# A change to a kernel

A Trainium2 kernel in Tile. Each change is traced through the code before it is run; then its result is given, and at the end why.

## The inputs

From the reference program:

~~~python
kernel_name = 'mk_gnn_preln_d1_gnn_r16_673c24'
~~~

The reference program's inputs, by name, type and shape:

~~~text
x: float32 [1024, 512]
src: int32 [16384]
dst: int32 [16384]
L0_gnn_cond: float32 [16, 256, 512]
L0_gnn_bn_w: float32 [512]
L0_gnn_bn_b: float32 [512]
L0_gnn_gcn_in_w: float32 [512, 512]
L0_gnn_gcn_in_b: float32 [512]
L0_gnn_gcn_out_w: float32 [512, 512]
L0_gnn_gcn_out_b: float32 [512]
L0_gnn_Wq: float32 [4, 512, 512]
L0_gnn_Wk: float32 [4, 512, 512]
L0_gnn_Wv: float32 [4, 512, 512]
L0_gnn_Wo: float32 [4, 512, 512]
L0_gnn_ln2_w: float32 [4, 512]
L0_gnn_ln2_b: float32 [4, 512]
L0_gnn_ln3_w: float32 [4, 512]
L0_gnn_ln3_b: float32 [4, 512]
L0_gnn_geglu_w: float32 [4, 512, 4096]
L0_gnn_geglu_b: float32 [4, 4096]
L0_gnn_ffo_w: float32 [4, 2048, 512]
L0_gnn_ffo_b: float32 [4, 512]
~~~

## The kernel

This version passes the check below. Parts that the changes do not touch are left out, as marked.

~~~python
from contextlib import ExitStack, contextmanager, nullcontext
from itertools import islice
import concourse.bass as bass
import concourse.tile as tile
from concourse import mybir
from concourse.masks import make_identity
from concourse._compat import with_exitstack
F32 = mybir.dt.float32
F16 = mybir.dt.float16
BF16 = mybir.dt.bfloat16
F32R = mybir.dt.float32r
I32 = mybir.dt.int32
# ... lines 13 to 16 left out
P = 128
# ... lines 18 to 49 left out
):
    nc = tc.nc
    pin = tc.keep_in_program_order
# ... lines 53 to 55 left out
    L = Wq.shape[0]
# ... lines 57 to 59 left out
    NB = N // P
    KC = D // P
    HP = H // 2
    ET = E // P
    NPG = N // BS
    NG = NB
    R = DFF // D
    MB = M // P
    assert (D, DC, DH, NPG) == (512, 512, 64, 64) and M == 256
    const = ctx.enter_context(tc.tile_pool(name="const", bufs=1))
    slots = ctx.enter_context(tc.tile_pool(name="slots", bufs=35))
    work = ctx.enter_context(tc.tile_pool(name="work", bufs=10))
    hpool = ctx.enter_context(tc.tile_pool(name="hpool", bufs=1))
    rows = ctx.enter_context(tc.tile_pool(name="rows", bufs=1))
    small = ctx.enter_context(tc.tile_pool(name="small", bufs=4))
    dram = ctx.enter_context(tc.tile_pool(name="dram", bufs=1, space=bass.MemoryType.DRAM))
    psum = ctx.enter_context(tc.tile_pool(name="psum", bufs=8, space=bass.MemoryType.PSUM))
# ... lines 77 to 86 left out
    def in_order(engine):
        traced = nc.cur_bb.bb.instructions
        n = len(traced)
        before = next((i for i in reversed(traced) if i.engine == engine), None)
        yield
        for i in traced[n:]:
            if i.engine == engine:
                if before is not None:
                    tc.add_manual_dep(i, before.name, mybir.DependencyInfo(
                        mybir.DependencyClass.NoSync, mybir.DependencyReason.DATA))
                before = i
    @contextmanager
    def behind_traced(*engines):
        traced = nc.cur_bb.bb.instructions
        n = len(traced)
        last = {e: next(i for i in reversed(traced) if i.engine == e) for e in engines}
# ... lines 103 to 107 left out
    def expect_none(label):
        with behind_traced(mybir.EngineType.PE):
            tc.mark_branch_hint_location(label, "LikelyTaken", [mybir.EngineType.PE])
    def bank(name):
        return psum.tile([P, 512], F32, tag="bank", name=name)
    def t512(name, dtype=F32):
        return work.tile([P, 512], dtype, tag="t512", name=name)
    def slot(name):
        return slots.tile([P, 2, 512], F32, tag="slot", name=name)
    def slots_of(n, name):
        return [slot(f"{name}_{i}") for i in range(n)]
# ... lines 119 to 126 left out
    def share(wide):
        shared.close()
        pool = shared.enter_context(tc.tile_pool(name="shared", bufs=2 if wide else 3))
        share.columns, share.pool = 3 * D // 2 if wide else D, pool
    def three_halves(name):
        return share.pool.tile([P, share.columns], F32, tag="gs2", name=name)
    def load_row(vec, offset, name):
        t = three_halves(name)[:, :D]
# ... lines 135 to 178 left out
    def scaled(xts, mv, rstd, name, to=None):
        xns = []
        for i, xt in enumerate(xts):
            xn = to[i] if to else t512(f"xn_{name}_{i}")
            scaled.last = nc.vector.tensor_scalar(xn, xt, mv[:, 2 * i:2 * i + 1],
                                                  rstd[:, i:i + 1], OP.subtract, OP.mult)
            xns.append(xn)
        return xns
# ... lines 187 to 206 left out
    LN2W, LN2B, LN3W, LN3B = (i * L * KC for i in range(4))
# ... lines 208 to 212 left out
    cond_dram = dram.tile([NG, 3, 2, P, 1024], F32, name="cond_dram")
# ... lines 214 to 216 left out
    def turn_cond(g, by=(0, 1), each=lambda ins: ins):
        t = slots_of(2, f"ct_0_{g}")
        for i, ctile in enumerate(raw_conds.pop(g)):
            pt = four(transposed(ctile, f"cond_{g}_{i}", each))
            for k in range(2):
                to, of = t[k][:, :, i * P:(i + 1) * P], pt[:, 2 * k:2 * k + 2, :]
                if by[k]:
                    nc.vector.tensor_copy(to, of)
                else:
                    nc.scalar.copy(to, of)
# ... lines 227 to 236 left out
        of = cond[2 * g:2 * g + 2].rearrange("a m c -> (a m) c").bitcast(U16)
# ... lines 238 to 244 left out
    def join_cond(g):
        t = slots_of(2, f"ct_0_{g}")
        for k, of in enumerate(raw_conds.pop(g)):
# ... lines 248 to 251 left out
            else:
                nc.scalar.copy(to, planes)
        raw_x[0, g] = t
    def fetch_cond(g):
        if g in BY_QUEUE:
            raw_conds[g] = [t512(f"cq_{g}_{k}") for k in range(KC)]
# ... lines 258 to 260 left out
        elif g < NG:
            raw_conds[g] = [t512(f"cond_{g}_{i}") for i in range(2 * MB)]
# ... lines 263 to 272 left out
    def load_parts(l, g):
        if g < NG:
# ... lines 275 to 281 left out
    def left_parts(x, name, t=None, between=None, third_behind=None):
        parts = [slots_of(len(x), f"{n}_{name}") for n in ("ah", "al", "as")]
        for h, l, s, x in zip(*parts, x):
# ... lines 285 to 289 left out
            if t:
                with tc.issue_after(third_behind.ins) if third_behind else nullcontext():
# ... lines 292 to 313 left out
    def right_flow(x, name, to):
        h, l, s = (slot(f"{n}_{name}") for n in ("bh", "bl", "bs"))
# ... lines 316 to 324 left out
    def split_cond(g, behind=None):
        if g < NG:
            conds[g] = [[], [], []]
            for i, x in enumerate(raw_x.pop((0, g))):
                with tc.issue_after(behind.ins) if behind and i else nullcontext():
# ... lines 330 to 335 left out
    def plain(to, left, c, right, of=range(KC)):
# ... lines 337 to 339 left out
    class Twelve:
        def __init__(self, name, left, c, right, to, by):
            self.name, self.left, self.c, self.right = name, left, c, right
            self.to, self.by = to, by
        def multiply(self, which, start, stop):
            left, right = self.left[which], self.right[which]
            for k in range(KC):
                pin(nc.tensor.matmul(self.bank,
# ... lines 348 to 352 left out
        def begin(self):
# ... lines 354 to 357 left out
        def end(self):
            self.multiply(2, False, True)
            if self.by:
                nc.vector.tensor_copy(self.to(), self.bank)
            else:
                nc.scalar.copy(self.to(), self.bank)
    def staggered(units, beside):
        for i, u in enumerate(units):
            u.begin()
# ... lines 367 to 379 left out
    def keys(l, g, wk, n=0, by=(0, 1)):
        to = blocks_in(kTs, g, f"kT_{l}_{g}")
        return [Twelve(f"k_{l}_{g}_{c}", wk, c, conds[g], to(c), by[c % 2]) for c in range(n, KC)]
    def values(l, g, wv, n=0, by=(0, 1)):
        to = blocks_in(vs, g, f"v_{l}_{g}")
        return [Twelve(f"v_{l}_{g}_{c}", conds[g], c, wv, to(c), by[c % 2])
# ... lines 386 to 388 left out
    gp = graph.enter_context(tc.tile_pool(name="graph", bufs=1))
# ... lines 390 to 394 left out
    for nb in range(NB):
# ... lines 396 to 401 left out
    ids_f = slot("ids_f").rearrange("p a b -> p (a b)")
# ... lines 403 to 409 left out
    at = 0
    for vec in (ln2_w, ln2_b, ln3_w, ln3_b):
        nc.gpsimd.dma_start(prow[at:at + L * KC, :], vec.rearrange("l (k p) -> (l k) p", p=P))
        at += L * KC
    for vec in (bn_w, bn_b):
        nc.gpsimd.dma_start(prow[at:at + KC, :], vec.rearrange("(k p) -> k p", p=P))
        at += KC
# ... lines 417 to 463 left out
    nc.scalar.copy(edges_t, pe[:, :2 * P].rearrange("p (a b) -> p a b", a=2))
# ... lines 465 to 471 left out
    ids_made = nc.scalar.copy(ids, ids_f)
    (_, load_act, load_pe, load_dve, _), (unsorted,) = nc.values_load_multi_w_load_instructions(total_out, min_val=0,
                                                                   max_val=2 * P)
# ... lines 475 to 498 left out
    for nb, xn in enumerate(scaled(xb, mean, root, "x", xb)):
# ... lines 500 to 510 left out
    nc.scalar.copy(cols, pc[:, :n_cols])
    nc.scalar.copy(gcols, pg[:, :P])
# ... lines 513 to 551 left out
        for _ in project_steps(*args):
# ... lines 553 to 563 left out
    sums = slot("sums")
# ... lines 565 to 580 left out
    acc, counted = {}, {}
# ... lines 582 to 584 left out
    def count(t):
# ... lines 586 to 591 left out
        for j in touched(t):
# ... lines 593 to 605 left out
            if done:
                nc.scalar.copy(counts[j // 2][:, :, j % 2 * HALF:(j % 2 + 1) * HALF], to)
                counted[j] = t
        for j, when in list(counted.items()):
            if t - when >= 8:
                if j % 2:
                    degrees(j // 2, C[j // 2], t512(f"part_{j // 2}"))
                    save_counts(j // 2)
                del counted[j]
    def count_any():
# ... lines 616 to 620 left out
        to, key, keys_of = hall[:, 0, :ET], hall[:, 0, ET:2 * ET], hall[:, 0, 2 * ET:4 * ET]
# ... lines 622 to 626 left out
        for pair in range(NB // 2):
            for q in range(2):
                d, of = 2 * pair + q, keys_of[:, q * ET:(q + 1) * ET]
# ... lines 630 to 642 left out
            for q in range(2):
                d = 2 * pair + q
                for i in range(2):
                    nc.scalar.copy(whole[q][:, i, :], banks[2 * q + i])
# ... lines 647 to 649 left out
                nc.scalar.copy(C[d].bitcast(F32R), whole[q])
# ... lines 651 to 669 left out
    steps = (step for nb in range(NB)
             for step in project_steps(nb, h0T, w_in, "in",
                                       lambda nb, ph: nc.scalar.copy(hs_in[nb], ph)))
    turn_cond(1, (0, 0))
    begun = {n: slots_of(2, f"{n}_begun") for n in ("k0", "v0", "k1")}
    def begin(n, c, left, right):
        a = bank(f"begun_{n}_{c}")
        plain(a, left, c, right)
        nc.scalar.copy(begun[n][c // 2][:, c % 2, :], a)
    with tc.issue_after(shifted_last.ins):
        for c in range(2):
            begin("k0", c, raw_wk, raw_x[0, 0])
    with ExitStack() as behind:
        for begun_by in (scaled_last, shifted_last):
            behind.enter_context(tc.issue_after(begun_by.ins))
        for t in range(ET):
            if t % (ET // (NB * KC)) == 0:
                next(steps)
            count(t)
            if t % 10 == 4 and t // 10 < EARLY:
                turn_by_queue(t // 10, t512)
            if t == ET - 6:
                expect_none("stray")
        for _ in steps:
# ... lines 694 to 697 left out
        begin("k1", 0, raw_wk, raw_x[0, 1])
        first_v = bank("begun_v0")
        with tc.issue_after(load_dve.ins):
            for j in counted:
                if j % 2:
                    degrees(j // 2, C[j // 2], t512(f"part_{j // 2}"))
# ... lines 704 to 706 left out
        value_last = next(i for i in reversed(nc.cur_bb.bb.instructions)
                          if i.engine == mybir.EngineType.PE)
    last = small.tile([P, NB], F32, tag=f"rs_y{NB}", name="last_deg", bufs=4)[:, :1]
    nc.vector.tensor_copy(last, pdeg[:, NB - 1:NB])
    with tc.If(unsorted > 0, label="stray"):
        count_any()
        first = next(i for i in nc.cur_bb.bb.instructions if i.engine == mybir.EngineType.PE)
# ... lines 714 to 746 left out
                        nc.tensor.matmul(pas[d // 4][k][:, c0:c0 + P],
                                         part[s][:, k * P:(k + 1) * P], by_sources(left)[:, s, :],
                                         start=False, stop=False, skip_group_check=True)
    graph.close()
    parts_pool = graph.enter_context(tc.tile_pool(name="parts", bufs=NB))
    high_rows = [parts_pool.tile([P, 512], F32, tag="high", name=f"high_{nb}") for nb in range(NB)]
    parts_in = of_twelve_bits(high_rows), of_twelve_bits(rows_of("hs_low"))
    for nb in range(NB):
        own, hi = hs_in[nb], high_rows[nb]
        nc.scalar.mul(parts_in[0][nb], own, root[:, nb:nb + 1])
        nc.vector.scalar_tensor_tensor(parts_in[1][nb], own, root[:, nb:nb + 1], hi, OP.mult,
                                       OP.subtract)
        if nb == 0:
            nc.scalar.copy(begun["v0"][0][:, 0, :], first_v)
            rsqrt(last, "deg_last", to=root[:, NB - 1:NB])
    def into_h(d, pa):
        nc.vector.scalar_tensor_tensor(h[d], pa, root[:, d:d + 1], h[d], OP.mult, OP.add)
    def acc_tile(name):
        return accs.tile([P, 512], F32, tag="acc", name=name)
    def turn(xn, to_halves, c0, wcol, bcol, name, by=(0, 1), each=lambda ins: ins):
        pt = transposed(xn, name, each)
        for k in range(KC):
            to = to_halves[k // 2][:, k % 2, c0:c0 + P]
            of = pt[:, k * P:(k + 1) * P]
            w, b = cols[:, wcol + k:wcol + k + 1], cols[:, bcol + k:bcol + k + 1]
            if by[k % 2]:
                nc.vector.tensor_scalar(to, of, w, b, OP.mult, OP.add)
            else:
                nc.scalar.activation(to, of, AF.Identity, bias=b, scale=w)
    def planes_of(t):
# ... lines 777 to 784 stand in the diff
        planes = xn.bitcast(U16).rearrange("p (w k n) -> p w k n", w=2, n=P)
        for i, to in enumerate(to_halves):
            words = to.bitcast(U16)[:, :, 2 * c0:2 * (c0 + P)]
            copy(words.rearrange("p k (n w) -> p w k n", w=2), planes[:, :, 2 * i:2 * i + 2, :])
    def scale_columns(to_halves, wcol, bcol, by=(0, 1), at=slice(0, 4 * P)):
        for k in range(KC):
            to = to_halves[k // 2][:, k % 2, at]
            w, b = cols[:, wcol + k:wcol + k + 1], cols[:, bcol + k:bcol + k + 1]
            if by[k % 2]:
                nc.vector.tensor_scalar(to, to, w, b, OP.mult, OP.add)
            else:
                nc.scalar.activation(to, to, AF.Identity, bias=b, scale=w)
    class Across:
        def __init__(self, t, name):
            self.t, self.name, self.turned = t, name, None
        def send(self):
            self.turned, self.t = self.t, t512(f"pT_{self.name}")
            send_across(self.turned, self.t)
        def land(self):
            if self.turned is not None:
                nc.vector.tensor_copy(words_of(self.t), planes_of(self.turned))
    def scores(l, g, qT, kT, between=None):
        c0 = (g % 4) * P
        probs = {}
        banks = [bank(f"sc_{l}_{g}_{u}") for u in range(4)]
        for c2 in range(2):
            for a in range(2):
                for j in range(2):
                    pj = slice(j * DH, (j + 1) * DH)
                    for b in range(2):
                        pin(nc.tensor.matmul(
# ... lines 816 to 827 left out
        def soften(u):
            ps3 = banks[u].rearrange("p (a m) -> p a m", a=2)
            pr = t512(f"pr_{l}_{g}_{u}")
# ... lines 831 to 842 left out
        with in_order(mybir.EngineType.Activation):
# ... lines 844 to 850 left out
    def mix(l, g, probs, v, hooks, each=pin, by=(0, 1)):
        po = bank(f"po_{l}_{g}")
        def weigh(c2, pTs):
            for a in range(2):
                c = 2 * c2 + a
                for b in range(2):
                    for m in range(MB):
                        for j in range(2):
                            n0 = c * P + b * NPG
                            at = (a * MB + m) * P + b * NPG
                            each(nc.tensor.matmul(
                                po[j * DH:(j + 1) * DH, n0:n0 + NPG],
                                v[b][:, m, c * P + j * DH:c * P + (j + 1) * DH],
                                pTs[j][:, at:at + NPG],
                                start=(m == 0), stop=(m == MB - 1)))
        turned = [], []
        for u in range(4):
            pT = probs[u].t
            if probs[u].turned is None:
                pt, pT = transposed(pT, f"pr_{l}_{g}_{u}", each), t512(f"pT_{l}_{g}_{u}")
                if by[u % 2]:
                    nc.vector.tensor_copy(pT, pt)
                else:
                    nc.scalar.copy(pT, pt)
# ... lines 875 to 879 left out
        parts = high, low, third = [t512(f"o{n}_{l}_{g}") for n in "hls"]
# ... lines 881 to 888 left out
        for which, to in enumerate((y, y, x)):
# ... lines 890 to 899 left out
    def out_parts(l, wo):
        high = four_wide(f"oh_{l}")
        low = slots_of(2, f"ol_{l}")
        third = [acc_tile(f"os_{l}_{c}") for c in range(HP)]
# ... lines 904 to 919 left out
    def stage(x, to, name):
        t = three_halves(f"gs2_{name}")
# ... lines 922 to 927 left out
    def staged(l):
        def columns(c, n):
            return geglu_w[l][2 * n * P:2 * (n + 1) * P, c:c + M if c % DFF == 0 else c + P]
        def fetch(j):
            if j < 2:
                tiles = [acc_tile(f"gp_{l}_{j}_{n}") for n in range(2)]
# ... lines 934 to 936 left out
            else:
                tiles = [acc_tile(f"gx_{l}_{j}_{k}") for k in range(2)]
# ... lines 939 to 978 left out
    class HalfWeights:
# ... lines 980 to 982 left out
        def load(self, j):
            parts = slots_of(3, f"gp_{self.l}_{j}")
            for i, t in enumerate(parts):
                self.last = nc.sync.dma_start(self.tall(t),
                                              half_dram[j, :, :, i].rearrange("n p f -> p n f"))
            self.parts[j] = [self.tall(t) for t in parts]
        def tall(self, t):
            return flat(t).rearrange("p (k f) -> p k f", k=KC)
    class Half(Twelve):
        def __init__(self, name, left, c, right, emit):
            self.name, self.left, self.c, self.right, self.emit = name, left, c, right, emit
        def multiply(self, which, start, stop):
            for k in range(KC):
                right = self.right[k // 2][which]
                pin(nc.tensor.matmul(self.bank,
# ... lines 998 to 1005 left out
    def halves(l, half, weights, right, f):
        def of_column(c):
            cv = l * 2 * DFF // P + c
            gate = t512(f"gg_{l}_{half}_{c}")
# ... lines 1010 to 1017 left out
            return [Half(f"g{j}_{l}_{half}_{c}", weights.parts[j], c, right, emit)
# ... lines 1019 to 1024 left out
    def right_beside(name, x, h, s):
        low = slot(f"gl_{name}")
        nc.scalar.mul(h.bitcast(F32R), x, INWARD / TINY)
        less = [t512(f"gt_{name}_{k}") for k in range(2)]
        for k in range(2):
            nc.scalar.mul(less[k], h[:, k, :], TINY)
        for k in range(2):
            yield low
            pin(nc.vector.scalar_tensor_tensor(low.bitcast(F32R)[:, k, :], x[:, k, :], 1.0 / TINY,
                                               h[:, k, :], OP.mult, OP.subtract))
            pin(nc.gpsimd.tensor_tensor(s.bitcast(F32R)[:, k, :], low[:, k, :], less[k],
                                        OP.subtract))
    def split_left(x, h, l, s, t):
        yield pin(nc.scalar.mul(h.bitcast(F32R), x, INWARD * TINY))
        split_left.low = pin(nc.vector.scalar_tensor_tensor(l.bitcast(F32R), h, -1.0 / TINY, x,
                                                            OP.mult, OP.add))
        yield split_left.low
        for at in range(0, x.shape[-1], 512):
            h_at, l_at, s_at = (t[:, at:min(at + 512, x.shape[-1])] for t in (h, l, s.bitcast(F32R)))
            split_left.last = pin(t.tensor_tensor(s_at, h_at, l_at, OP.subtract))
# ... lines 1045 to 1047 left out
    class Chunk:
        def __init__(self, l, r, c):
            self.n, self.c = f"{l}_{r}_{c}", c
            self.cv = l * 2 * DFF // P + r * KC + c
            self.x = [flat(slot(f"gxa_{self.n}")), t512(f"gxb_{self.n}")]
# ... lines 1053 to 1060 left out
        def sums(self):
            a, b, last = (columns_of(x) for x in self.x)
            for to, x, y, op in ((a[:, 3], a[:, 2], b[:, 1], OP.add),
# ... lines 1064 to 1066 left out
                pin(nc.gpsimd.tensor_tensor(to, x, y, op))
        def split_steps(self, low, t):
            if low:
                last = three_halves(f"gs2_{self.n}")
                all_to = [[t512(f"g{n}b_{self.n}") for n in "hls"],
                          [last[:, i * M:(i + 1) * M] for i in range(3)]]
            else:
                all_to = [[flat(slot(f"g{n}a_{self.n}")) for n in "hls"]]
# ... lines 1075 to 1078 left out
            for flow in flows:
                next(flow)
            yield
            while flows:
                flow = flows.pop(0)
                if next(flow, None):
# ... lines 1085 to 1089 left out
        def multiply(self, i, which, to, start, stop):
            for k in range(2):
                pin(nc.tensor.matmul(to, self.part(i, which)[:, k, :],
# ... lines 1093 to 1095 left out
        def begin(self, i):
# ... lines 1097 to 1100 left out
        def scale(self, i):
            to = self.begin(i)
            pin(nc.scalar.mul(to, to, 1.0 + TINY))
        def scale_onto(self, i, term):
            to = self.banks.get(i)
            if to is None:
                to = self.begin(i)
            pin(nc.vector.scalar_tensor_tensor(to, to, 1.0 + TINY, term, OP.mult, OP.add))
# ... lines 1109 to 1112 left out
        def gate(self, to, of):
            cg = self.cv + DFF // P
            pin(nc.scalar.activation(to, of, AF.Gelu, bias=gcols[:, cg:cg + 1]))
# ... lines 1116 to 1118 left out
        def end_first(self):
            self.s1 = acc_tile(f"gs1_{self.n}")
            pin(nc.scalar.copy(self.s1, self.end(0)))
        def steps(self, sum_next, begun=False):
            n, bias = self.n, gcols[:, self.cv:self.cv + 1]
            def add(to, x, y):
                pin(nc.vector.tensor_tensor(to, x, y, OP.add))
# ... lines 1126 to 1133 left out
            u2, u3 = (acc_tile(f"g{x}_{n}") for x in ("u2", "u3"))
# ... lines 1135 to 1142 left out
            g1 = acc_tile(f"g1_{n}")
            if begun:
                self.begin(2)
# ... lines 1146 to 1153 left out
            g0 = acc_tile(f"g0_{n}")
# ... lines 1155 to 1158 left out
            pin(nc.vector.scalar_tensor_tensor(f0, a, bias, g0, OP.add, OP.mult))
            yield
            pin(nc.vector.scalar_tensor_tensor(f1, d, bias, g1, OP.add, OP.mult))
            self.f.store(self.c)
    class StagedChunk(Chunk):
        def __init__(self, l, c):
# ... lines 1165 to 1167 left out
            for i, t in enumerate(long):
                nc.sync.dma_start(self.blocks(flat(t)), self.home(slice(0, 4), i))
# ... lines 1170 to 1174 left out
        def load_rest(self):
            short = [t512(f"gb{i}_{self.n}") for i in range(3)]
            for i, t in enumerate(short):
                nc.sync.dma_start(self.blocks(t), self.home(slice(4, 6), i))
            end = three_halves(f"gs2_{self.n}")[:, :3 * M]
# ... lines 1180 to 1182 left out
    class Gated:
        def __init__(self, l, r):
            self.n, self.r, self.tiles = f"{l}_{r}", r, []
        def of(self, c):
            if c == len(self.tiles):
                self.tiles.append(slot(f"fT_{self.n}_{c}"))
# ... lines 1189 to 1193 left out
    class Output:
        def __init__(self, l):
            self.l, self.raw, self.f, self.raw_w, self.w, self.banks = l, {}, {}, {}, {}, {}
        def fetch(self, n):
            if n < 2 * UNITS:
                s, u = divmod(n, UNITS)
                self.raw[n] = slot(f"fr_{self.l}_{n}")
# ... lines 1201 to 1204 left out
        def fetch_w(self, u):
            if u < UNITS:
                self.raw_w[u] = slot(f"wff_{self.l}_{u}")
                nc.sync.dma_start(self.raw_w[u], ffo_w[self.l][2 * u * P:2 * (u + 1) * P, :].rearrange(
                    "(k p) f -> p k f", p=P))
        def split_w(self, u):
            x, name = self.raw_w.pop(u), f"wff_{self.l}_{u}"
            h, l, s = self.w[u] = [slot(f"{n}_{name}") for n in ("bh", "bl", "bs")]
            pin(nc.scalar.mul(twelve_bits(h), x, INWARD / TINY))
            yield
            for k in range(2):
                pin(nc.vector.scalar_tensor_tensor(
# ... lines 1217 to 1219 left out
                pin(nc.vector.scalar_tensor_tensor(
# ... lines 1221 to 1225 left out
        def products(self, n):
            s, u = divmod(n, UNITS)
            left, right = self.f.pop(n), self.w[u]
            for b in range(4):
# ... lines 1230 to 1232 left out
                for which, to in enumerate((y, y, x)):
                    if which:
                        yield
                    for k in range(2):
                        pin(nc.tensor.matmul(
# ... lines 1238 to 1245 left out
    class Rows:
        def __init__(self, l, half, x):
            self.x, self.n, self.parts = x, f"ln2_{l}_{half}", [[], [], []]
        def high(self, i):
            for n, part in zip("hls", self.parts):
                part.append(slot(f"b{n}_{self.n}_{i}"))
# ... lines 1252 to 1262 left out
    class QueryWeights:
# ... lines 1264 to 1269 left out
        def rest(self, i):
            for n, part in zip("ls", self.parts[1:]):
                part.append(slot(f"a{n}_wq_{self.l}_{i}"))
# ... lines 1273 to 1277 left out
    def queries(l, half, wq, rows, by):
        to = blocks_in(qTs, half, f"qT_{l}_{half}")
        return [Twelve(f"q_{l}_{half}_{c}", wq.parts, c, rows.parts, to(c), by[c % 2])
                for c in range(KC)]
    qTs = {}
    xns, wq = {}, None
# ... lines 1284 to 1293 left out
    def scale_first(half, root):
        blocks = range(4 * half, 4 * half + 4)
        xns.update(zip(blocks, scaled([h[nb] for nb in blocks], mv_first[half], root,
                                      f"ln2_0_{4 * half}")))
        scale_first.last = scaled.last
    def scaled_by_act(blocks, mv, root, name):
# ... lines 1300 to 1303 left out
        def scale(*which, to=None):
            for i in which or range(n):
                nb = blocks[i]
                xns[nb] = to[i] if to else t512(f"xn_{name}_{nb}")
                nc.scalar.activation(xns[nb], h[nb], AF.Identity, bias=less[:, i:i + 1],
# ... lines 1309 to 1321 left out
    def turn_first(l, blocks, by=((0, 1),)):
        for i, nb in enumerate(blocks):
            xn, c0 = xns.pop(nb), nb % 4 * P
            turn(xn, lnT[nb // 4], c0, LN2W + l * KC, LN2B + l * KC, f"ln2_{l}_{nb}",
                 by[i % len(by)], pin)
# ... lines 1327 to 1332 left out
    accs = ctx.enter_context(tc.tile_pool(name="accs", bufs=6))
    wos = ctx.enter_context(tc.tile_pool(name="wos", bufs=1))
    for n in range(EARLY, len(BY_QUEUE) * KC):
        turn_by_queue(n, acc_tile)
# ... lines 1337 to 1340 left out
    def load_counts():
        again = [t.bitcast(F32R).rearrange("p a b -> p (a b)") for t in slots_of(NB, "ce")]
        for to, of in zip(again, c_dram):
            nc.gpsimd.dma_start(to, of.rearrange("p d n -> p (d n)"))
        nc.sync.dma_start(dinv_dram.rearrange("n p -> p n"), dinv)
        row = [t512(f"dinv_{half}") for half in range(2)]
# ... lines 1347 to 1351 left out
    def load_base():
        pairs = slots_of(NB // 2, "base")
        for i, pair in enumerate(pairs):
            nc.sync.dma_start(pair, base_dram[2 * i:2 * i + 2].rearrange("n p d -> p n d"))
# ... lines 1356 to 1365 left out
    class RowsInTurn(dict):
        def __init__(self, name):
            self.name = name
        def take(self, nb):
            pair = slot(f"{self.name}_{nb // 2}")
            for i in range(2):
                self[nb // 2 * 2 + i] = pair[:, i, :]
# ... lines 1373 to 1382 left out
    for l in range(L):
# ... lines 1384 to 1386 left out
        if l:
            units = keys(l, 0, wk, by=(0, 0)) + values(l, 0, wv, by=(0, 0))
            units[0].to()
        else:
            root = deviations(mv_first[1], "ln2_0_4")
            for i in range(2):
                wq.high(i)
                with waiting_for(rsqrt.last, mybir.EngineType.Pool):
# ... lines 1395 to 1408 left out
        def join_some(copy, *blocks):
            for nb in blocks:
                join(xns.pop(nb), lnT[nb // 4], nb % 4 * P, copy)
        def join_first():
# ... lines 1413 to 1415 left out
            join_some(nc.scalar.copy, 0)
            norm_more()
        def scale_more(*which):
            to_scale[0](*which, to={i: acc_tile(f"xn_ln2_{l}_{half[1][i]}") for i in which})
        def send_more():
            for nb in half[1]:
                send_across(xns[nb], t512(f"pl_ln2_{l}_{nb}"))
        def join_more():
            lnT.append(slots_of(2, f"ln2T_{l}_1"))
            join_some(nc.scalar.copy, 4)
        def scale_turned(half):
            scale_columns(lnT[half], LN2W + l * KC, LN2B + l * KC)
# ... lines 1428 to 1440 left out
        if l:
            with in_order(mybir.EngineType.Activation), in_order(mybir.EngineType.DVE):
                staggered(units, {
                    0: join_first,
                    1: lambda: (join_some(nc.scalar.copy, 1),
# ... lines 1446 to 1452 left out
                staggered_queries(0, first_rows, {
                    0: lambda: (join_some(nc.scalar.copy, 5),
# ... lines 1455 to 1459 left out
        else:
            with in_order(mybir.EngineType.Activation), in_order(mybir.EngineType.DVE):
# ... lines 1462 to 1479 left out
        ln3T, ln3S, right = [], [], {}
        def take_ln3():
            ln3T.extend(slots_of(2, f"ln3T_{l}_{i}") for i in range(len(ln3T), 2))
            ln3S.extend(slots_of(3, f"ln3S_{l}"))
            right.update(zip((5, 6, 4, 3), (ln3S[1], ln3T[1][0], ln3S[0], ln3S[2])))
        def ln3_norm(*blocks, behind=None):
            with tc.issue_after(behind.ins) if behind else nullcontext():
                if blocks:
                    of = [h[nb] for nb in blocks]
                    name = f"ln3_{l}_{blocks[0]}"
                    xns.update(zip(blocks, scaled(of, *moments(of, name), name)))
        def ln3_turn(nb, by=(0, 1), each=lambda ins: ins):
            turn(xns.pop(nb), ln3T[nb // 4], nb % 4 * P, LN3W + l * KC, LN3B + l * KC,
                 f"ln3_{l}_{nb}", by, each)
        def ln3_sums(t, *blocks, third=nc.gpsimd):
            at = slice(blocks[0] % 4 * P, (blocks[-1] % 4 + 1) * P)
            b11, b12, b21, b22 = (ln3T[i][k][:, :, at] for k in range(2) for i in range(2))
            s0, s1, s2 = (x[:, :, at] for x in ln3S)
# ... lines 1498 to 1500 left out
        def ln3_last_sum(t, *blocks):
            at = slice(blocks[0] % 4 * P, (blocks[-1] % 4 + 1) * P)
            b12, b22 = (ln3T[1][k][:, :, at] for k in range(2))
# ... lines 1504 to 1508 left out
        fetched = {}
        def fetch_x(nb):
            if not fetched:
                with waiting_for(scores.last, mybir.EngineType.SP):
                    fetched["bias"] = load_row(gcn_out_b, 0, "bias_out")
            fetched[nb] = acc_tile(f"x_again_{nb}") if len(fetched) < 3 else three_halves(f"x_again_{nb}")
            nc.sync.dma_start(fetched[nb], x[nb * P:(nb + 1) * P, :])
        def base_of(nb):
            xt, bias_out, xn = fetched.pop(nb), fetched["bias"], t512(f"again_{nb}")
            nc.scalar.activation(xn, xt, AF.Relu, bias=x_shift[:, nb:nb + 1],
                                 scale=x_root[:, nb:nb + 1])
            nc.vector.tensor_tensor(xt, xt, bias_out, OP.add)
            nc.vector.tensor_tensor(xt, xt, xn, OP.add)
            nc.sync.dma_start(base_dram[nb], xt)
        ffb = []
        share(False)
        def add_bias(t, *blocks):
            if not ffb:
                with waiting_for(scores.last, mybir.EngineType.SP):
                    ffb.append(load_row(ffo_b, l * D, f"ffb_{l}"))
            for nb in blocks:
                t.tensor_tensor(h[nb], h[nb], ffb[0], OP.add)
        mv_kept = mv_first[0]
        def scale_kept():
            root = deviations(mv_kept, f"ln3_{l}_0")
            return scaled_by_act(range(4), mv_kept, root, f"ln3_{l}")
        kept_steps = []
        def turn_kept():
            scale = scale_kept()
            yield
# ... lines 1539 to 1548 stand in the diff
                next(kept_steps[0])
        def join_kept(*blocks, copy=nc.vector.tensor_copy):
            if not ln3T:
                ln3T.append(slots_of(2, f"ln3T_{l}_0"))
            for nb in blocks:
                join(xns.pop(nb), ln3T[nb // 4], nb % 4 * P, copy)
        def ln3_norm_by_act(*blocks):
            name = f"ln3_{l}_{blocks[0]}"
            mv, root = moments([h[nb] for nb in blocks], name)
            scale = scaled_by_act(blocks, mv, root, name)
            return lambda: scale(to=[acc_tile(f"xn_{name}_{nb}") for nb in blocks])
        def nothing():
            pass
        ends = []
        staging = staged(l)
        items = dict(EARLY_ITEMS if l == 0 else LATE_ITEMS)
        def stage_some(*place):
            with behind_traced(mybir.EngineType.DVE, mybir.EngineType.Activation):
                for _ in range(items.pop(place, 0)):
                    next(staging)
        for g in range(NG - 2):
            if not g:
                probs = scores(l, g, qT, kTs.pop(g))
                for u in range(4 if l else 2):
                    probs[u].send()
            wo_flow = out_parts(l, wo) if not g else iter(())
            wo = next(wo_flow, wo)
            for nb in BASES.get((l, g), ()):
                fetch_x(nb)
            k = keys(l, g + 1, wk, 1 if l == 0 and g == 0 else 0)
            for i, u in enumerate(k):
                u.begin()
                if not i:
                    for end in ends:
                        end()
                if i > 1:
                    k[i - 2].end()
                if i < 3:
                    probs[i].land()
# ... lines 1588 to 1594 stand in the diff
            k[-2].end()
            if l == g == 0:
                next(wo_flow)
            else:
                for _ in wo_flow:
                    pass
            if l:
                load_parts(l, g + 2)
            v = values(l, g + 1, wv)
            oT = mix(l, g, probs, vs.pop(g), (k[-1].end, v[0].begin), by=(0, 0 if l == g == 0 else 1))
            if l == g == 0:
                next(wo_flow)
            probs = scores(l, g + 1, qT, kTs.pop(g + 1), v[1].begin)
            if l == g == 0:
                with tc.issue_after(scores.second.ins):
                    for _ in wo_flow:
                        pass
            with tc.issue_after(scores.last.ins):
                oT = oT()
            for nb in BASES.get((l, g), ()):
                with tc.issue_after(scores.last.ins), \
                        waiting_for(scores.last, mybir.EngineType.Activation):
                    base_of(nb)
            if l == 0:
                fetch_cond(g + 3)
# ... lines 1620 to 1639 stand in the diff
            v[2].end()
# ... lines 1641 to 1654 stand in the diff
            if g == NG - 3:
                add_bias(nc.vector, *range(4))
        assert not items and next(staging, None) is None
        g = NG - 2
        last = l == L - 1
        f_first = Gated(l, 0)
        Chunk.rights = {}
        chunks = [(r, c) for r in range(1, R) for c in range(KC)]
        ready = []
        def load():
            if chunks:
                ready.append(Chunk(l, *chunks.pop(0)))
        def sum_chunk(n):
            if n < len(ready):
                ready[n].sums()
        def begin_split(n, low, t=nc.gpsimd):
            flow = ready[n].split_steps(low, t) if n < len(ready) else iter(())
            next(flow, None)
            return flow
        rights = {}
        def split_right(i, x, at=None, pool=False):
            if i not in rights:
                rights[i] = slots_of(3, f"gr_{l}_{i}")
            h, low, third = rights[i]
            pieces = [slice(0, 2)] if at else [slice(0, 1), slice(1, 2)]
            at = at or slice(0, 512)
            nc.scalar.mul(twelve_bits(h)[:, :, at], x[:, :, at], INWARD / TINY)
            for k in pieces:
                nc.vector.scalar_tensor_tensor(twelve_bits(low)[:, k, at], x[:, k, at], 1.0 / TINY,
                                               h[:, k, at], OP.mult, OP.subtract)
            yield
            for k in pieces:
                if pool:
                    more = t512(f"gt_{l}_{i}_{k.start}")[:, None, :]
                    nc.scalar.mul(more, h[:, k, at], TINY)
                    nc.gpsimd.tensor_tensor(twelve_bits(third)[:, k, at], low[:, k, at], more,
                                            OP.subtract)
                else:
                    nc.vector.scalar_tensor_tensor(twelve_bits(third)[:, k, at], h[:, k, at], -TINY,
                                                   low[:, k, at], OP.mult, OP.add)
        def split_early(i):
            for _ in split_right(i, ln3T[0][i]):
                pass
        def send_turned(normalise):
            normalise()
            for nb in (NG - 4, NG - 3):
                with tc.issue_after(weights.last.ins):
                    send_across(xns[nb], t512(f"pl_ln3_{l}_{nb}"))
            next(early, None)
        def split_late(at):
            flows = [split_right(i, x, at) for i, x in late]
            for _ in range(2):
                for flow in flows:
                    next(flow, None)
        take_ln3()
        weights = HalfWeights(l)
        with in_order(mybir.EngineType.DVE):
            k = keys(l, g + 1, wk, by=(0, 0))
# ... lines 1713 to 1764 stand in the diff
        g = NG - 1
        lnT = None
        Chunk.rights.update(rights)
        late = (7, ln3T[1][0]), (2, ln3T[1][1])
        half_0 = halves(l, 0, weights, [rights[i] for i in (0, 1)], f_first)
        half_1 = halves(l, 1, weights, [rights.setdefault(i, slots_of(3, f"gr_{l}_{i}"))
                                        for i, block in late], f_first)
        with in_order(mybir.EngineType.DVE):
# ... lines 1773 to 1780 stand in the diff
                add_bias(nc.vector, g - 3, g - 2)
# ... lines 1782 to 1793 stand in the diff
            for _ in attn_out(l, g, oT, wo, pin):
                pass
            moments_into(mv_last[:, 2:], [h[g]], f"ln3_{l}_{g}")
            xns.update(zip((g - 1, g), scaled([h[g - 1], h[g]], mv_last,
                                              deviations(mv_last, f"ln3_{l}_{g}"), f"ln3_{l}_{g}")))
            units[1].begin()
            units[0].end()
            ln3_sums(nc.vector, g - 3, g - 2)
            share(True)
            ffb.clear()
            with tc.issue_after(scores.last.ins):
                ffb.append(load_row(ffo_b, l * D, f"ffb_again_{l}"))
            ready[0].load_rest()
            units[2].begin()
            units[1].end()
            units[3].begin()
            ln3_turn(g - 1, (1, 1), pin)
            ln3_turn(g, (0, 0), pin)
            split_late(slice(2 * P, 4 * P))
            units[2].end()
            ready[0].begin_first()
            units[3].end()
            ready[0].begin(1)
            ln3_sums(nc.vector, g - 1, g, third=nc.vector)
            ln3_last_sum(nc.gpsimd, g - 3, g - 2)
            ln3_last_sum(nc.gpsimd, g - 1, g)
        Chunk.rights[2] = rights[2]
        def right_alone(name, x, h, s):
            low = slot(f"gl_{name}")
            for k in range(2):
                nc.scalar.mul(h.bitcast(F32R)[:, k, :], x[:, k, :], INWARD / TINY)
            for k in range(2):
                yield low
                pin(nc.vector.scalar_tensor_tensor(low.bitcast(F32R)[:, k, :], x[:, k, :], 1.0 / TINY,
                                                   h[:, k, :], OP.mult, OP.subtract))
                pin(nc.vector.scalar_tensor_tensor(s.bitcast(F32R)[:, k, :], h[:, k, :], -TINY,
                                                   low[:, k, :], OP.mult, OP.add))
        def late_parts():
            for i in LATE:
# ... lines 1833 to 1836 left out
                else:
                    high, mid = slot(f"gr_{name}"), slot(f"gs_{name}")
                flow = (right_alone if i in ALONE else right_beside)(name, x, high, mid)
                Chunk.rights[i] = high, next(flow), mid
# ... lines 1841 to 1844 left out
        def fill(n=1):
            for _ in range(n):
                next(parts, None)
        units = half_1(0) + half_1(1)
        units[0].begin()
        ready[0].end_first()
        fill(3)
        units[1].begin()
        units[0].end()
        with behind_traced(mybir.EngineType.Activation):
            fill(3)
        ready.append(StagedChunk(l, PLAIN + 1))
        units[2].begin()
        units[1].end()
        fill(1)
        units[3].begin()
        units[2].end()
        first_flow = ready[0].steps(lambda: None, True)
        for _ in range(2):
            next(first_flow)
        units[3].end()
        fill(1)
        load()
        def split_rest(short, behind=None):
            long = begin_split(0, False)
            next(long, None)
            with waiting_for(behind or split_left.low, mybir.EngineType.Pool):
# ... lines 1872 to 1876 left out
        before, short = None, iter(())
        for r in range(R):
            f = Gated(l, r) if r else f_first
            for c in range(0 if r else PLAIN, KC):
# ... lines 1881 to 1890 left out
                if before:
                    next(flow)
                if 0 < n < 8:
                    next(ahead)
                for _ in islice(short, 2):
                    pass
                if before:
                    next(flow)
                the_last = (r, c) == (R - 1, KC - 1)
                if before and r:
                    if not the_last:
                        split_rest(short)
                    load()
                for _ in parts:
                    pass
                if the_last:
                    with in_order(mybir.EngineType.Activation), in_order(mybir.EngineType.DVE), \
                            in_order(mybir.EngineType.Pool):
                        output.split(0, nc.gpsimd, lambda: split_rest(short, left_parts.low))
                    output.fetch(1)
                for step in range(3):
                    if before:
                        next(before, None)
                    next(flow)
                    if before and not r and step == 0:
                        split_rest(short)
                        load()
                    if step == 2 and not before:
                        with in_order(mybir.EngineType.DVE):
                            add_bias(nc.vector, NG - 2, NG - 1)
                    if step == 1 and not before:
                        ready[0].load_rest()
                        sum_chunk(1)
                        load()
# ... lines 1925 to 1929 left out
                if n == 0:
                    next(ahead)
        output.fetch_w(2)
        next(before)
        first_unit = output.products(0)
        for _ in range(2):
            next(first_unit)
        for _ in before:
# ... lines 1938 to 1956 left out
        else:
# ... lines 1958 to 1971 left out
            def send_first():
                for nb in half[0]:
                    send_across(xns[nb], t512(f"pl_ln2_{l + 1}_{nb}"))
# ... lines 1975 to 1984 left out
        with in_order(mybir.EngineType.DVE):
            for n in range(2 * UNITS):
# ... lines 1987 to 1989 left out
                for _ in range(5):
                    next(ahead, None)
                for _ in output.products(n) if n else first_unit:
                    pass
                beside.get(n, nothing)()
            if not last:
# ... lines 1996 to 1999 left out
                next(more_wv)
    shared.close()
    for nb in range(4, 8):
# ... lines 2003 to 2012 left out
    with tc.If(unsorted > 0, label="left"):
        add_left_turned(slot("left_out"), hs_out, pas)
# ... lines 2015 to 2025 left out
    for nb in range(NB):
        of, at = turned[nb // 4], slice(nb % 4 * P, (nb % 4 + 1) * P)
        y, x = bank(f"py_{nb}"), bank(f"px_{nb}")
        for which, to in enumerate((y, y, x)):
            for k in range(KC):
                nc.tensor.matmul(to, twelve_bits(of[which][k // 2])[:, k % 2, at],
# ... lines 2032 to 2068 left out
~~~

## The check

Each version is built for the chip and then run in the instruction-level simulator with its race detector on. The run must end, and the outputs must be finite and agree with the reference within bounds. A version can fail by a data race, a semaphore race, a deadlock, NaN or inf, wrong values, a read of memory that it has not written, or a refusal by the build. The simulator fills memory that was never written with NaN and refuses most reads of bytes that still belong to an earlier tile. Tile gives a tile its slot at its first write; tiles of one tag take their slots in the order in which the code first writes them, while other ready work may be reordered; a deadlock over slots is found when the kernel is built.

## Change 1, to the kernel above

~~~diff
--- before.py
+++ after.py
@@ -777,8 +777,8 @@
         return t.bitcast(U16).rearrange("p (w c) -> p w c", w=2)
     def words_of(t):
         return t.bitcast(U16).rearrange("p (c w) -> p w c", w=2)
-    def send_across(t, by):
-        nc.vector.tensor_copy(planes_of(by), words_of(t))
+    def send_across(t, by, copy=nc.vector.tensor_copy):
+        copy(planes_of(by), words_of(t))
         nc.sync.dma_start(planes_of(t).rearrange("p w (k n) -> p (w k) n", n=P), by.bitcast(U16),
                           transpose=True)
     def join(xn, to_halves, c0, copy=nc.vector.tensor_copy):
@@ -1539,10 +1539,11 @@
             to = {}
             for nb in range(5):
                 if nb < 4:
-                    to[nb] = (three_halves if nb > 1 else acc_tile)(f"xn_ln3_{l}_{nb}")
+                    to[nb] = (three_halves if l and nb > 1 else acc_tile)(f"xn_ln3_{l}_{nb}")
                     scale(nb, to=to)
                 if nb:
-                    send_across(xns[nb - 1], t512(f"pl_ln3_{l}_{nb - 1}"))
+                    send_across(xns[nb - 1], t512(f"pl_ln3_{l}_{nb - 1}"),
+                                nc.vector.tensor_copy if l else nc.scalar.copy)
                 yield
         def next_kept():
             with behind_traced(mybir.EngineType.DVE, mybir.EngineType.Activation):
@@ -1588,7 +1589,7 @@
                     if i == 2:
                         probs[3].land()
                 stage_some(g, "k", i)
-                if l and g == NG - 3 and i:
+                if g == NG - 3 and i:
                     next_kept()
                 if l or g or i:
                     next(wo_flow, None)
@@ -1620,20 +1621,20 @@
                 split_cond(g + 2, None if g else scores.last)
             v[0].end()
             stage_some(g, "v")
-            if l and g == NG - 3:
+            if g == NG - 3:
                 next_kept()
             v[2].begin()
             v[1].end()
             pieces = attn_out(l, g, oT, wo, pin)
             next(pieces)
-            n = {3: 0, 4 if l else 5: 2}.get(g)
+            n = {3: 0, 4: 2}.get(g)
             if n is not None:
                 moments_into(mv_kept[:, 2 * n:2 * n + 4], [h[n], h[n + 1]], f"ln3_{l}_{n}")
             def send(*which):
                 for u in which:
                     probs[u].send()
             v[3].begin()
-            if l and g == NG - 3:
+            if g == NG - 3:
                 next_kept()
             send(0, 1)
             next(pieces)
@@ -1641,14 +1642,11 @@
             next(pieces, None)
             send(2, 3)
             ends = [v[3].end]
-            if l and g == NG - 4:
+            if g == NG - 4:
                 kept_steps.append(turn_kept())
                 next_kept()
-            if g == NG - 3:
-                if l:
-                    join_kept(0, 1)
-                else:
-                    scale_kept()()
+            if l and g == NG - 3:
+                join_kept(0, 1)
             if l == 0 and g + 3 < NG:
                 join_cond(g + 3)
             stage_some(g, "end")
@@ -1713,52 +1711,39 @@
             k[0].begin()
             for end in ends:
                 end()
-            if l:
-                join_kept(2, copy=nc.scalar.copy)
-            else:
-                ln3_turn(0, (1, 1), pin)
-                ln3_turn(1, (0, 0), pin)
+            if not l:
+                join_kept(0)
+            join_kept(2 if l else 1, copy=nc.scalar.copy)
             k[1].begin()
             for u in range(4):
                 probs[u].land()
-            if l:
-                join_kept(3, copy=nc.scalar.copy)
-                scale_columns(ln3T[0], LN3W + l * KC, LN3B + l * KC)
-            else:
-                ln3_turn(2, (1, 1), pin)
-                ln3_turn(3, (0, 0), pin)
+            if not l:
+                join_kept(2, copy=nc.scalar.copy)
+            join_kept(3, copy=nc.scalar.copy)
+            scale_columns(ln3T[0], LN3W + l * KC, LN3B + l * KC)
             k[2].begin()
             k[0].end()
-            normalise = (ln3_norm_by_act if l else ln3_norm)(g - 2, g - 1)
+            normalise = ln3_norm_by_act(g - 2, g - 1)
             k[3].begin()
             k[1].end()
             k[2].end()
             v = values(l, g + 1, wv, by=(0, 0))
             act_order = ExitStack()
-            if l:
-                act_order.enter_context(in_order(mybir.EngineType.Activation))
-                early = split_right(0, ln3T[0][0])
-                next(early)
-                for j in (1, 0):
-                    weights.load(j)
+            act_order.enter_context(in_order(mybir.EngineType.Activation))
+            early = split_right(0, ln3T[0][0])
+            next(early)
+            for j in (1, 0):
+                weights.load(j)
             oT = mix(l, g, probs, vs.pop(g), (
-                k[-1].end, lambda: send_turned(normalise) if l else split_early(0), v[0].begin))
-            if not l:
-                weights.load(1)
+                k[-1].end, lambda: send_turned(normalise), v[0].begin))
             probs = scores(l, g + 1, qT, kTs.pop(g + 1), v[1].begin)
             for u in range(2):
                 probs[u].send()
             oT = oT()
-            if not l:
-                weights.load(0)
             split_early(1)
             v[0].end()
-            if not l:
-                ln3_turn(g - 2, (1, 1), pin)
             v[2].begin()
             v[1].end()
-            if not l:
-                ln3_turn(g - 1, (0, 0), pin)
             v[3].begin()
             v[2].end()
             act_order.close()
@@ -1773,8 +1758,7 @@
             units = half_0(0) + half_0(1)
             before = oT
             def attn_before():
-                if l:
-                    join_kept(NG - 4, NG - 3, copy=nc.scalar.copy)
+                join_kept(NG - 4, NG - 3, copy=nc.scalar.copy)
                 for _ in attn_out(l, g - 1, before, wo, pin):
                     pass
                 moments_into(mv_last[:, :2], [h[g - 1]], f"ln3_{l}_{g - 1}")
@@ -1782,12 +1766,11 @@
             mv_last = small.tile([P, 4], F32, tag="mv2", name=f"mv_last_{l}", bufs=2)
             for u in range(2):
                 probs[u].land()
-            with in_order(mybir.EngineType.Activation) if l else nullcontext():
+            with in_order(mybir.EngineType.Activation):
                 oT = mix(l, g, probs, vs[g], (v[3].end, attn_before))
                 vs.pop(g)
                 oT = oT()
-                if l:
-                    scale_columns(ln3T[1], LN3W + l * KC, LN3B + l * KC, at=slice(0, 2 * P))
+                scale_columns(ln3T[1], LN3W + l * KC, LN3B + l * KC, at=slice(0, 2 * P))
                 split_late(slice(0, 2 * P))
                 units[0].begin()
             ready.append(StagedChunk(l, PLAIN))
~~~

### Trace

1. The diff by hunk.
 - `send_across` gains `copy`: it writes t512 `by`, then a transposing DMA writes `t`.
 - `turn_kept`: in layer 0, `xn_ln3` tiles 2 and 3 also become `acc_tile`, and the copy goes to ScalarE.
 - Three `next_kept` guards lose `l`.
 - The moments of h[2], h[3] move from g=5 to g=4 in layer 0.
 - At the loop end, layer 0 starts `turn_kept` at g=4 and no longer calls `scale_kept()()`; `join_kept(0, 1)` stays under `if l`.
 - Block g=6: layer 0 joins 0 on VectorE and 1, 2, 3 on ScalarE; it uses `ln3_norm_by_act`, an early `split_right`, weight loads (1, 0) and Activation order.
 - Block g=7: `join_kept(NG - 4, NG - 3)`, Activation order and `scale_columns` in every layer.

2. Sizes. `turn_first` covers 4-block halves and `range(4, 8)` closes the rows, so NB = NG = 8. NG-4 is 4 and NG-3 is 5. With D=512 KC is 4. With DH=64 there are 8 heads, because `mix` walks c=0..3 with two heads each, so HP=4.

3. Does the new `copy` suit its engine? `planes_of(by)` and `words_of(t)` are uint16 views of SBUF tiles. ScalarE computes in fp32, and every uint16 value is below 2^24, so a copy is exact. The operands are in SBUF, so the PSUM write rule does not apply. This one holds.

4. Could two transposing streams overlap? `send_across` issues from `nc.sync` in every layer. The Trainium skill, on the DMA page, counts the DMA transposes issued from SP as one stream; its corruption needs two streams. The printed lines add none.

5. Does the generator get the right number of steps? At g=4 one `next_kept` runs `scale_kept()` up to its first `yield`. At g=5 i=1, 2, 3 run nb=0, 1, 2; the call after `v[0].end()` runs nb=3; the call after `v[3].begin()` runs nb=4, which only sends tile 3. That is five trips of `range(5)`. All come before `add_bias(nc.vector, *range(4))`, so the normalised values read h without the bias.

6. Are the statistics there? At g=3, n=0 writes columns 0:4 from h[0], h[1]. At g=4, n=2 writes columns 4:8 from h[2], h[3], whose attention was added at g=2 and 3. `turn_kept` starts later in the same trip. All eight columns are therefore written when `deviations` reads.

7. Do tiles 4 and 5 and `weights.last` exist when `send_turned` uses them? `normalise()` fills xns[4], xns[5] first, and `weights.load(j)` for 1 and 0 is traced before `mix`, so `weights.last` is set. `take_ln3()` precedes `join_kept(0)`, so ln3T[0] is allocated, and blocks 0 to 3 are all joined before `scale_columns`.

8. Now the pool tag "acc": `accs` has `bufs=6`. Who holds slots in layer 0 at g=5? `third = [acc_tile(f"os_{l}_{c}") for c in range(HP)]` takes four, written at g=0 through `wo_flow`. `wo` is passed to `attn_out(l, g, oT, wo, pin)` in every trip and again at g=7, and products have three parts (`(y, y, x)`). The body of `attn_out` is left out; the printed name and the return of `out_parts` as `wo` place the third part among its operands. That leaves two free slots. The other users fit that count: `fetch` takes `acc_tile` in pairs, and `fetch_x` takes `acc_tile` only while `len(fetched) < 3`, with the bias counted. The old line for layer 1 fits too: two `acc_tile` and two `three_halves`.

9. Layer 0 by hand at g=5. i=1: `scale(0)` writes xn0 into the fifth slot. i=2: `scale(1)` writes xn1 into the sixth, and xn0 is sent. i=3: `scale(2)` needs a seventh slot. Does `send_across` free xn0? No: the tile is the destination of the transposing DMA, and its reader is `join(xns.pop(nb), ...)`. In layer 1 that join for 0 and 1 is traced at the end of g=5; in layer 0 the join of xn0 is `join_kept(0)` in the g=6 block. So `scale(2)` waits for `join_kept(0)`, which is written later. Tiles of one tag are first written in code order, so `scale(3)` waits as well.

10. Can the scheduler simply bring `join_kept(0)` forward? It is on VectorE, inside `with in_order(mybir.EngineType.DVE)`. `in_order` takes `before` as the last VectorE instruction traced and adds an edge from every VectorE instruction of the block back along that chain. What is the last one before the block? The final statement of the g=5 trip is `add_bias(nc.vector, *range(4))`, whose last instruction is `t.tensor_tensor(h[nb], h[nb], ffb[0], OP.add)` for nb=3. Between it and the block stand `take_ln3()` and `HalfWeights(l)`, which print no VectorE work.

11. What does that add wait for? It overwrites h[3], and `scale(3)` reads h[3] with `nc.scalar.activation(xns[nb], h[nb], ...)`, traced earlier, so the write waits for that read. The chain is: `scale(2)` and `scale(3)` wait for a slot from `join_kept(0)`; `join_kept(0)` waits for the add on h[3]; the add waits for `scale(3)`. It is closed. The four "os" tiles offer no way out, since their last readers are the attention outputs of g=6 and g=7, which lie beyond the same ordered VectorE block.

12. Does it matter in layer 1? There xn2 and xn3 come from the "gs2" pool and the join of 0 and 1 precedes the add, so no loop arises.

13. Remaining places. `ln3_norm_by_act` takes two more acc tiles in layer 0, worsening the shortage. `weights.load` takes six of the 35 slots earlier in layer 0; the total live set cannot be formed from the printed lines. `share.pool` is unaffected.

14. Weighing. Data values, statistics and step counts agree. The fault met first is the slot cycle on "acc" in layer 0, found when the kernel is built and independent of the schedule, provided the four "os" tiles live through the layer as the printed uses indicate. The forecast is a deadlock; the residual doubt is the hidden body of `attn_out`.

Verdict before the run: it deadlocks (chance of passing: 13 in 100).

### Result

The version deadlocked.

~~~text
DeadlockException: Deadlock detected!
Tile xn_ln3_0_2_7780 (needed by I-7781, InstActivation from kernel.py::1308) is waiting for a slot of tag 'acc' of pool 'accs' (bufs=6); all of that tag's slots are held by os_0_0_6091, os_0_1_6092, os_0_2_6093, os_0_3_6094, xn_ln3_0_0_7719, xn_ln3_0_1_7740.
If the tiles on a line above must be live at the same time, raise bufs= for their tag or give some of them another tag.
  line 2048, in kernel: with _tile.TileContext(nc) as tc:
~~~

## Trying a fix

Steps 9 to 11 found it: xn_ln3_0_2_7780 is step 9's seventh tile, and the six holders (os_0_0 to os_0_3, xn_ln3_0_0, xn_ln3_0_1) fill bufs=6. Layer 0 must join blocks 0 and 1 before add_bias, as layer 1 does.

~~~diff
--- before.py
+++ after.py
@@ -1646,5 +1646,5 @@
                 kept_steps.append(turn_kept())
                 next_kept()
-            if l and g == NG - 3:
+            if g == NG - 3:
                 join_kept(0, 1)
             if l == 0 and g + 3 < NG:
@@ -1712,12 +1712,8 @@
             for end in ends:
                 end()
-            if not l:
-                join_kept(0)
-            join_kept(2 if l else 1, copy=nc.scalar.copy)
+            join_kept(2, copy=nc.scalar.copy)
             k[1].begin()
             for u in range(4):
                 probs[u].land()
-            if not l:
-                join_kept(2, copy=nc.scalar.copy)
             join_kept(3, copy=nc.scalar.copy)
             scale_columns(ln3T[0], LN3W + l * KC, LN3B + l * KC)
~~~

The joins of 0 and 1 now stand before add_bias and outside the ordered VectorE block, so they free two acc slots for xn2 and xn3 without waiting for h[3]. The acc peak stays at six and gs2 is untouched. The ln3T slots are first written slightly earlier. Left-out staging items of layer 0 at g=5 may still need acc pairs or slots, and slot space at g=6 and g=7 remains unproven; a pass is somewhat likelier than not. Chance of passing: 57 in 100.

The patched version passed the check.

The pass confirms that joining 0 and 1 at the end of g=5 breaks the cycle; the patched version was not run on a chip. The patch cures the fault. It takes layer 0's joins of blocks 0 and 1 out of the g=6 block and moves block 1's from ScalarE to VectorE, while blocks 2 and 3 are still joined there on ScalarE. The tiles xn2 and xn3 still wait for the slots that the joins of 0 and 1 free. "Layer 0 must join" is too strong: the message also offers more `bufs=` or another tag. The forecast's staging doubt was a guess at left-out lines.

## Why change 1 failed

The deciding rule is that a tag has `bufs` slots and one is freed only after its tile's last access. Before the change, layer 0 ran `scale_kept()()`, which without `to` takes its tiles from `t512`, not from "acc". Layer 1 takes only two of its four `xn_ln3` tiles for blocks 0 to 3 from "acc" and joins 0 and 1 before the add.

On a chip. The build stops while the instructions are being ordered, so no program exists and nothing reaches a chip.

The trace in hindsight. Steps 8 to 11 decided it, and they hold. Step 8 rested on the left-out body of `attn_out`; the list of holders settles that the four `os` tiles are still live. Step 11's use of those tiles in the g=6 and g=7 attention remains inferred. Step 13's shortage from `ln3_norm_by_act` is no second fault: its two tiles are still taken from "acc" in the patched version, after the joins of blocks 2 and 3, and that version passes.

To carry over. When a change makes one branch take more tiles from a shared tag, count the long-lived holders against `bufs`, find the traced place of the last access that frees each tile, and check whether any chain of data dependencies and ordering edges puts that access behind an instruction that waits for the slot.
